# A change to a kernel

A Trainium2 kernel in raw Bass. Each change is traced through the code before it is run; then its result is given, and at the end why.

## The inputs

From the reference program:

~~~python
kernel_name = 'mk_perceiver_d1_seqx_r4_40e0aa'
~~~

The reference program's inputs, by name, type and shape:

~~~text
x: float32 [64, 32, 512]
ctx_512: float32 [64, 257, 128]
L0_xattn_Wq: float32 [2048, 512]
L0_xattn_w_kc_q: float32 [16, 128, 384]
L0_xattn_w_kc_kv: float32 [16, 128, 128]
L0_xattn_W_qr: float32 [16, 384, 64]
L0_xattn_W_kr: float32 [16, 128, 64]
L0_xattn_Wo: float32 [512, 2048]
L0_attn_basis_q: float32 [64, 512]
L0_attn_phase_q: float32 [512, 64]
L0_attn_amp_q: float32 [512, 64]
L0_attn_basis_k: float32 [64, 512]
L0_attn_phase_k: float32 [512, 64]
L0_attn_amp_k: float32 [512, 64]
L0_attn_basis_v: float32 [64, 512]
L0_attn_phase_v: float32 [512, 64]
L0_attn_amp_v: float32 [512, 64]
L0_attn_basis_o: float32 [64, 512]
L0_attn_phase_o: float32 [512, 64]
L0_attn_amp_o: float32 [512, 64]
L0_ffn_amp_w: float32 [512, 512]
L0_ffn_amp_b: float32 [512]
L0_ffn_ph_w: float32 [512, 512]
L0_ffn_ph_b: float32 [512]
L0_ffn_ent_w: float32 [2, 512, 2048]
L0_ffn_ent_b: float32 [2, 2048]
L0_ffn_ent_pw: float32 [2, 2048, 512]
L0_ffn_ent_pb: float32 [2, 512]
L0_ffn_path_w: float32 [2, 2, 512, 512]
L0_ffn_path_b: float32 [2, 2, 512]
L0_ffn_phase: float32 [2, 2, 512]
L0_ffn_ln3_g: float32 [2, 512]
L0_ffn_ln3_b: float32 [2, 512]
L0_ffn_ln4_g: float32 [2, 512]
L0_ffn_ln4_b: float32 [2, 512]
~~~

## The kernel

This version passes the check below. Parts that the changes do not touch are left out, as marked.

~~~python
from contextlib import ExitStack
import numpy as np
import concourse.bass as bass
from concourse import mybir
ALU = mybir.AluOpType
ACT = mybir.ActivationFunctionType
F32 = mybir.dt.float32
F32R = mybir.dt.float32r
AX_X = mybir.AxisListType.X
P = 128
B, S, D = 64, 32, 512
L, DC = 257, 128
H, K = 16, 128
DQ, R = 384, 64
HARM, HD = 64, 32
FE = 2048
TILES = B * S // P
BT = P // S
CD, CQ, CF = D // P, DQ // P, FE // P
SG = 8
NSG = S // SG
HG = 4
EPS = 1e-5
PI = float(np.pi)
W_Q, W_KCQ, W_QR, W_QR2, W_KR, W_KV, W_O, W_ALL = np.cumsum([0, D, DQ, CQ * R, CQ * R, P, P, D]).tolist()
def wait(engine, sem, value):
    if isinstance(value, int) and value <= 0:
        return
    engine.wait_ge(sem, value)
def repeat(engine, count, body):
    body(0)
    with engine.Fori(1, count) as i:
        body(i)
def multiply_parts(nc, out, left, right, start, stop):
    nc.tensor.matmul(out, left[0], right[0], start=start, stop=False)
    nc.tensor.matmul(out, left[0], right[1], start=False, stop=False)
    return nc.tensor.matmul(out, left[1], right[0], start=False, stop=stop)
def low_part(nc, low, value, high):
    return nc.vector.tensor_tensor(low, value, high.bitcast(F32), ALU.subtract)
class Chain:
    def __init__(self, engine, sem, per_turn=0):
        self.engine, self.sem, self.per_turn, self.base, self.n = engine, sem, per_turn, 0, 0
    def turn(self, i):
        if not isinstance(i, int) or i > 0:
            assert self.n == self.per_turn, self.n
        self.base, self.n = i * self.per_turn, 0
    def __call__(self, instruction):
        self.n += 1
        instruction.then_inc(self.sem, 1)
        self.engine.wait_ge(self.sem, self.base + self.n)
def normalise_input(nc, x, x_t, ident, eps):
    with ExitStack() as ctx:
        sb = lambda n, s: ctx.enter_context(nc.sbuf_tensor(n, s, F32))
        sem = lambda n: ctx.enter_context(nc.semaphore(n))
# ... lines 55 to 59 left out
        flipped = ctx.enter_context(nc.psum_tensor("a_flipped", [P, 2, D], F32))
# ... lines 61 to 66 left out
        def _(sp):
            def body(i):
                for u in range(4):
                    wait(sp, normed, 4 * i + u - 3)
                    sp.dma_start(xin[:, u], x_tiles[bass.ds(4 * i + u, 1)].rearrange("t p d -> p (t d)")).then_inc(x_loaded[u], 16)
            repeat(sp, TILES // 4, body)
        @block.vector
        def _(dve):
            chain = Chain(dve, chained, 5)
            def body(i):
# ... lines 77 to 87 left out
                dve.wait_ge(normed, 4 * i + 4)
            repeat(dve, TILES // 4, body)
        @block.tensor
        def _(pe):
            def body(i):
                for u in range(4):
                    pe.wait_ge(normed, 4 * i + u + 1)
                    wait(pe, stored, 4 * i + u - 1)
                    for c in range(CD):
                        last = nc.tensor.transpose(flipped[:, u % 2, c * P:(c + 1) * P], xn[:, u, c * P:(c + 1) * P], ident[:])
                    last.then_inc(turned, 1)
            repeat(pe, TILES // 4, body)
        @block.scalar
        def _(act):
            def body(i):
# ... lines 103 to 109 left out
                for u in range(4):
                    act.wait_ge(turned, 4 * i + u + 1)
                    nc.scalar.activation(
                        x_t[:, :, :, bass.ds((4 * i + u) * BT, BT)].rearrange("p c s b -> p c b s"),
                        flipped[:, u % 2].rearrange("p (c b s) -> p c b s", c=CD, b=BT), ACT.Copy).then_inc(stored, 1)
            repeat(act, TILES // 4, body)
def query_path(nc, packed, rope_q, x_t, w_vo_dram, q_dram):
    with ExitStack() as ctx:
        sb = lambda n, s: ctx.enter_context(nc.sbuf_tensor(n, s, F32))
        sem = lambda n: ctx.enter_context(nc.semaphore(n))
# ... lines 120 to 128 left out
        ps = ctx.enter_context(nc.psum_tensor("b_ps", [P, 8, D], F32))
# ... lines 130 to 138 left out
        STEPS = HG * NSG
        TURNS = H // HG
        LAST = TURNS * STEPS
# ... lines 142 to 144 left out
        def a_count(i, hh, g):
            return (NSG + 1) * (HG * i + hh) + g + 1
        @block.sync
        def _(sp):
            def load(i, hh):
                wait(sp, qc_done, NSG * (HG * (i - 1) + hh + 1))
                sp.dma_start(w[:, hh], packed[bass.ds(HG * i + hh, 1)].rearrange("h p n -> p (h n)")).then_inc(w_loaded[hh], 16)
            def store(i, pair):
                sp.wait_ge(qc_stored, STEPS * i + (pair + 1) * STEPS // 2)
                sp.dma_start(q_out[:, :, bass.ds((2 * i + pair) * HG // 2 * S, HG // 2 * S)],
                             staged[:, pair].rearrange("p b h s -> p b (h s)")).then_inc(staged_out[pair], 16)
            def store_weights(i, hh):
                sp.wait_ge(a_stored, a_count(i, hh, NSG))
                sp.dma_start(w_vo_dram[:, bass.ds(HG * i + hh, 1)].rearrange("p h n -> p (h n)"), w_vo[:, hh % 2]).then_inc(w_vo_out[hh % 2], 16)
# ... lines 159 to 174 left out
        def rotated(engine, out, hh, g, column, which):
            weight = w[:, hh, column:column + CQ * R].rearrange("p (c r) -> p c r", c=CQ).unsqueeze(2)
            angle = table[:, which, :, g * SG:(g + 1) * SG].unsqueeze(3)
            shape = [P, CQ, SG, R]
            return engine.tensor_tensor(out, weight.to_broadcast(shape), angle.to_broadcast(shape), ALU.mult)
        @block.gpsimd
        def _(pool):
            pool.wait_ge(table_loaded, 16)
            def body(i):
                for hh, g, m in turn_steps:
                    n = STEPS * i + m
                    if g == 0:
                        pool.wait_ge(w_loaded[hh], 16 * (i + 1))
                    wait(pool, rot_ready, n - 1)
                    rotated(nc.gpsimd, sin_part[:, m % 2], hh, g, W_QR2, 1).then_inc(sin_ready, 1)
            repeat(pool, TURNS, body)
# ... lines 191 to 193 left out
            def store_m(n, slot):
                dve.wait_ge(m_done, n + 1)
                wait(dve, qr_done, n - 1)
                nc.vector.tensor_copy(m_sb[:, slot], ps[:, 2 + slot]).then_inc(m_stored, 1)
            def store_qc(n, m):
                hh, g = (m % STEPS) // NSG, m % NSG
                dve.wait_ge(qc_done, n + 1)
                out = staged[:, hh // 2, :, hh % 2, g * SG:(g + 1) * SG].rearrange("p b s -> p s b")
                nc.vector.tensor_copy(out, ps[:, 6 + m % 2].rearrange("p (s b) -> p s b", s=SG)).then_inc(qc_stored, 1)
# ... lines 203 to 218 left out
                        store_qc(n - 3, m - 3)
            repeat(dve, TURNS, body)
            store_m(LAST - 1, (STEPS - 1) % 2)
            for lag in (3, 2, 1):
                store_qc(LAST - lag, STEPS - lag)
        @block.tensor
        def _(pe):
            def project_query(i, hh, g):
                if g == 0:
                    pe.wait_ge(w_loaded[hh], 16 * (i + 1))
                wait(pe, a_stored, a_count(i, hh, g) - 2)
                for c in range(CD):
                    last = nc.tensor.matmul(ps[:, (hh + g) % 2], w[:, hh, W_Q + c * P:W_Q + (c + 1) * P],
                                            x_t[:, c, g * SG:(g + 1) * SG].rearrange("p s b -> p (s b)"),
                                            start=c == 0, stop=c == CD - 1)
                last.then_inc(a_done, 1)
            def product_m(n, m, hh):
                pe.wait_ge(rot_ready, n + 1)
                wait(pe, m_stored, n - 1)
                for c in range(CQ):
                    last = nc.tensor.matmul(ps[:, 2 + m % 2], w[:, hh, W_KCQ + c * P:W_KCQ + (c + 1) * P],
                                            rot[:, m % 2, c].rearrange("p s r -> p (s r)"), start=c == 0, stop=c == CQ - 1)
                last.then_inc(m_done, 1)
            def output_weight(i, hh):
                pe.wait_ge(a_stored, a_count(i, hh, NSG) - 2)
                nc.tensor.matmul(ps[:, (hh + NSG) % 2], w[:, hh, W_KV:W_KV + P], w[:, hh, W_O:W_O + D],
                                 start=True, stop=True).then_inc(a_done, 1)
            def reduce_query(n, m, i):
                hh, g = (m % STEPS) // NSG, m % NSG
                pe.wait_ge(m_stored, n + 1)
                pe.wait_ge(a_stored, a_count(i if m >= 0 else i - 1, hh, g))
                wait(pe, qr_stored, n - 1)
                for s in range(SG):
                    last = nc.tensor.matmul(ps[0:R, 4 + m % 2, s * B:(s + 1) * B], m_sb[:, m % 2, s * R:(s + 1) * R],
                                            q_sb[:, m % 2, s * B:(s + 1) * B], start=True, stop=True)
                last.then_inc(qr_done, 1)
            def carry_query(n, m):
                hh = (m % STEPS) // NSG
                pe.wait_ge(qr_stored, n + 1)
                wait(pe, qc_stored, n - 1)
                nc.tensor.matmul(ps[:, 6 + m % 2], w[0:R, hh, W_KR:W_KR + DC], qr_sb[:, m % 2],
                                 start=True, stop=True).then_inc(qc_done, 1)
            def body(i):
                first = isinstance(i, int)
                for hh, g, m in turn_steps:
                    n = STEPS * i + m
                    project_query(i, hh, g)
                    product_m(n, m, hh)
                    if g == NSG - 1:
                        output_weight(i, hh)
                    if m >= 2 or not first:
                        carry_query(n - 2, m - 2)
                    if m >= 1 or not first:
                        reduce_query(n - 1, m - 1, i)
            repeat(pe, TURNS, body)
            carry_query(LAST - 2, STEPS - 2)
            reduce_query(LAST - 1, STEPS - 1, TURNS - 1)
            carry_query(LAST - 1, STEPS - 1)
        @block.scalar
        def _(act):
            def store_qr(n, m):
                act.wait_ge(qr_done, n + 1)
                wait(act, qc_done, n - 1)
                nc.scalar.activation(qr_sb[:, m % 2], ps[0:R, 4 + m % 2], ACT.Copy).then_inc(qr_stored, 1)
            def body(i):
                first = isinstance(i, int)
                for hh, g, m in turn_steps:
                    n = STEPS * i + m
                    act.wait_ge(a_done, a_count(i, hh, g))
                    wait(act, qr_done, n - 1)
                    nc.scalar.activation(q_sb[:, m % 2], ps[:, (hh + g) % 2], ACT.Copy).then_inc(a_stored, 1)
                    if g == NSG - 1:
                        act.wait_ge(a_done, a_count(i, hh, NSG))
                        if hh >= 2 or not first:
                            act.wait_ge(w_vo_out[hh % 2], 16 * (2 * i + hh // 2))
                        nc.scalar.activation(w_vo[:, hh % 2], ps[:, (hh + NSG) % 2], ACT.Copy).then_inc(a_stored, 1)
                    if m >= 1 or not first:
                        store_qr(n - 1, m - 1)
            repeat(act, TURNS, body)
            store_qr(LAST - 1, STEPS - 1)
def cross_attention(nc, cache_t, rope_kv, x, q_dram, w_vo_dram, x1, stat, ident):
    with ExitStack() as ctx:
        sb = lambda n, s, dtype=F32: ctx.enter_context(nc.sbuf_tensor(n, s, dtype))
        pair = lambda n, s: [sb(f"{n}_{part}", s, F32R) for part in ("high", "low")]
        sem = lambda n: ctx.enter_context(nc.semaphore(n))
        CH = H // HG
        STEPS = BT * CH
        table = sb("c_table", [P, 2, L])
        raw = sb("c_raw", [P, BT, L])
        swapped = sb("c_swapped", [P, BT, L])
        part = sb("c_part", [P, 2, L])
        kv_t = sb("c_kv_t", [P, BT, L])
        kv = sb("c_kv", [P, BT, 2, P])
        kv_end = sb("c_kv_end", [1, BT, P])
        q = sb("c_q", [P, BT, H * S])
        peak = sb("c_peak", [P, 4])
        total = sb("c_total", [P, 4])
        inverse = sb("c_inverse", [P, 4])
        e = sb("c_e", [P, 4, L])
        e_t = sb("c_e_t", [P, 2, 2, H * S])
        e_t_end = sb("c_e_t_end", [1, 2, H * S])
        mixed = pair("c_mixed", [P, H, BT, S])
        w_vo = pair("c_w_vo", [P, H, D])
        w_vo_raw = sb("c_w_vo_raw", [P, 4, D])
        scratch = sb("c_scratch", [P, D])
        row_sum, neg_mean, squares = (sb(f"c_{n}", [P, 1]) for n in ("row_sum", "neg_mean", "squares"))
        sc_ps = ctx.enter_context(nc.psum_tensor("c_sc_ps", [P, 2, D], F32))
        et_ps = ctx.enter_context(nc.psum_tensor("c_et_ps", [P, 2, D], F32))
        mix_ps = ctx.enter_context(nc.psum_tensor("c_mix_ps", [P, 2, D], F32))
        out_ps = ctx.enter_context(nc.psum_tensor("c_out_ps", [P, D], F32))
        kv_ps = ctx.enter_context(nc.psum_tensor("c_kv_ps", [P, D], F32))
        table_loaded, x_loaded = sem("c_table_loaded"), sem("c_x_loaded")
        q_loaded = [sem(f"c_q_loaded{u}") for u in range(BT)]
        raw_loaded = [sem(f"c_raw_loaded{u}") for u in range(BT)]
        rotated_, kv_turned, kv_stored, pool_chained = sem("c_rotated"), sem("c_kv_turned"), sem("c_kv_stored"), sem("c_pool_chained")
        scored, peaked, exped, normed = sem("c_scored"), sem("c_peaked"), sem("c_exped"), sem("c_normed")
        turned, et_stored, mix_done, mix_stored = sem("c_turned"), sem("c_et_stored"), sem("c_mix_done"), sem("c_mix_stored")
        out_done, out_free, dve_chained = sem("c_out_done"), sem("c_out_free"), sem("c_dve_chained")
        w_vo_loaded, w_vo_rounded, w_vo_split, mix_rounded = (
            sem(f"c_{n}") for n in ("w_vo_loaded", "w_vo_rounded", "w_vo_split", "mix_rounded"))
        centred, squared, kept = sem("c_centred"), sem("c_squared"), sem("c_kept")
        CHUNKS = B * CH
        block = ctx.enter_context(nc.Block())
        q_in = q_dram.rearrange("b d h s -> b d (h s)")
        @block.sync
        def _(sp):
            sp.dma_start(table[:], rope_kv).then_inc(table_loaded, 16)
            def body(i):
                for u in range(BT):
                    b = BT * i + u
                    if isinstance(i, int):
                        wait(sp, w_vo_split, u)
                        sp.dma_start(w_vo_raw[:], w_vo_dram[:, 4 * u:4 * u + 4]).then_inc(w_vo_loaded, 16)
                    wait(sp, rotated_, b - BT + 1)
                    at = bass.ds(b, 1)
                    sp.dma_start(raw[:, u], cache_t[at].rearrange("b d l -> d (b l)")).then_inc(raw_loaded[u], 16)
                    half = DC // 2
                    for lo, hi in ((0, half), (half, 0)):
                        sp.dma_start(swapped[lo:lo + half, u], cache_t[at, hi:hi + half].rearrange("b d l -> d (b l)")).then_inc(raw_loaded[u], 16)
                    wait(sp, scored, CH * (b - BT + 1))
                    sp.dma_start(q[:, u], q_in[at].rearrange("b d x -> d (b x)")).then_inc(q_loaded[u], 16)
                    if isinstance(i, int) and u == 0:
                        sp.dma_start(x1[:], x.rearrange("(t p) d -> p t d", p=P)).then_inc(x_loaded, 16)
            repeat(sp, TILES, body)
        @block.gpsimd
        def _(pool):
            pool.wait_ge(table_loaded, 16)
            def body(i):
                for u in range(BT):
                    b = BT * i + u
                    pool.wait_ge(raw_loaded[u], 48 * (i + 1))
                    nc.gpsimd.tensor_tensor(part[:, 0], raw[:, u], table[:, 0], ALU.mult).then_inc(pool_chained, 1)
                    nc.gpsimd.tensor_tensor(part[:, 1], swapped[:, u], table[:, 1], ALU.mult).then_inc(pool_chained, 1)
                    pool.wait_ge(pool_chained, 2 * b + 2)
                    wait(pool, scored, CH * (b - BT + 1))
                    wait(pool, kv_turned, b - BT + 1)
                    nc.gpsimd.tensor_tensor(kv_t[:, u], part[:, 0], part[:, 1], ALU.add).then_inc(rotated_, 1)
                    pool.wait_ge(rotated_, b + 1)
            repeat(pool, TILES, body)
        @block.vector
        def _(dve):
            def find_peak(n, j):
                dve.wait_ge(scored, n + 1)
                wait(dve, exped, n - 3)
                nc.vector.tensor_reduce(peak[:, j % 4:j % 4 + 1], sc_ps[:, j % 2, 0:L], AX_X, ALU.max,
                                        negate=True).then_inc(peaked, 1)
            def normalise(n, j):
                k = j % 4
                dve.wait_ge(exped, n + 1)
                nc.vector.reciprocal(inverse[:, k:k + 1], total[:, k:k + 1]).then_inc(dve_chained, 1)
                dve.wait_ge(dve_chained, n + 1)
                nc.vector.tensor_scalar(e[:, k], e[:, k], inverse[:, k:k + 1], None, ALU.mult).then_inc(normed, 1)
            def store_mixed(t, u):
                dve.wait_ge(mix_rounded, BT * t + u + 1)
                low_part(nc, mixed[1][:, :, u], mix_ps[:, u % 2].rearrange("p (h s) -> p h s", h=H), mixed[0][:, :, u]).then_inc(mix_stored, 1)
            def add_out(t):
                dve.wait_ge(out_done, t + 1)
                row = x1[:, bass.ds(t, 1)].rearrange("p t d -> p (t d)")
                nc.vector.scalar_tensor_tensor(row, out_ps[:], 1.0, row, ALU.mult, ALU.add, accum_out=row_sum[:]).then_inc(out_free, 1)
                dve.wait_ge(out_free, t + 2)
                nc.vector.tensor_scalar(neg_mean[:], row_sum[:], -1.0 / D, None, ALU.mult).then_inc(centred, 1)
            def keep_moments(t):
                dve.wait_ge(squared, t + 1)
                nc.vector.tensor_copy(stat[:, 0, bass.ds(t, 1)], neg_mean[:])
                nc.vector.tensor_copy(stat[:, 1, bass.ds(t, 1)], squares[:]).then_inc(kept, 1)
            def body(i):
                first = isinstance(i, int)
                for j in range(STEPS):
                    n = STEPS * i + j
                    find_peak(n, j)
                    if j or not first:
                        normalise(n - 1, j - 1)
                    if j in stores:
                        back, u = stores[j]
                        if not (first and back):
                            store_mixed(i - back, u)
                    if j == 13 and not first:
                        add_out(i - 1)
                    if j == 15 and not first:
                        keep_moments(i - 1)
            stores = {13: (0, 0), 14: (0, 1), 1: (1, 2), 5: (1, 3)}
            dve.wait_ge(x_loaded, 16)
            dve.sem_inc(out_free, 1)
            dve.sem_inc(kept, 1)
            for k in range(H // 4):
                dve.wait_ge(w_vo_rounded, k + 1)
                low_part(nc, w_vo[1][:, 4 * k:4 * k + 4], w_vo_raw[:], w_vo[0][:, 4 * k:4 * k + 4]).then_inc(w_vo_split, 1)
            repeat(dve, TILES, body)
            normalise(CHUNKS - 1, STEPS - 1)
            store_mixed(TILES - 1, BT - 2)
            store_mixed(TILES - 1, BT - 1)
            add_out(TILES - 1)
            keep_moments(TILES - 1)
        @block.scalar
        def _(act):
            def exponential(n, j):
                k = j % 4
                act.wait_ge(peaked, n + 1)
                wait(act, turned, n - 3)
                nc.scalar.activation(e[:, k], sc_ps[:, j % 2, 0:L], ACT.Exp, bias=peak[:, k:k + 1],
                                     accum_out=total[:, k:k + 1]).then_inc(exped, 1)
            def store_turned(n, b, j):
                u, c = (j // CH) % 2, j % CH
                act.wait_ge(turned, n + 1)
                if c == 0:
                    wait(act, mix_done, b - 1)
                nc.scalar.activation(e_t[:, u, :, c * P:(c + 1) * P], et_ps[:, j % 2, 0:2 * P].rearrange("p (k x) -> p k x", k=2), ACT.Copy)
                nc.scalar.activation(e_t_end[:, u, c * P:(c + 1) * P], et_ps[0:1, j % 2, 2 * P:3 * P], ACT.Copy).then_inc(et_stored, 1)
            def square_row(t):
                act.wait_ge(centred, t + 1)
                act.wait_ge(kept, t + 1)
                row = x1[:, bass.ds(t, 1)].rearrange("p t d -> p (t d)")
                nc.scalar.activation(scratch[:], row, ACT.Square, bias=neg_mean[:], accum_out=squares[:]).then_inc(squared, 1)
            def store_kv(b, u):
                act.wait_ge(kv_turned, b + 1)
                wait(act, mix_done, b - BT + 1)
                nc.scalar.activation(kv[:, u], kv_ps[:, 0:2 * P].rearrange("p (k x) -> p k x", k=2), ACT.Copy)
                nc.scalar.activation(kv_end[:, u], kv_ps[0:1, 2 * P:3 * P], ACT.Copy).then_inc(kv_stored, 1)
            def round_mixed(t, u):
                act.wait_ge(mix_done, BT * t + u + 1)
                if u == 0:
                    wait(act, out_done, t)
                nc.scalar.activation(mixed[0][:, :, u], mix_ps[:, u % 2].rearrange("p (h s) -> p h s", h=H), ACT.Copy).then_inc(mix_rounded, 1)
            for k in range(H // 4):
                act.wait_ge(w_vo_loaded, 16 * (k + 1))
                nc.scalar.activation(w_vo[0][:, 4 * k:4 * k + 4], w_vo_raw[:], ACT.Copy).then_inc(w_vo_rounded, 1)
            def body(i):
                first = isinstance(i, int)
                for j in range(STEPS):
                    n, u = STEPS * i + j, j // CH
                    exponential(n, j)
                    if j >= 2 or not first:
                        store_turned(n - 2, BT * i + (j - 2) // CH, (j - 2) % STEPS)
                    if j % CH == 1:
                        store_kv(BT * i + u, u)
                    if j in rounds:
                        back, u = rounds[j]
                        if not (first and back):
                            round_mixed(i - back, u)
                    if j == 14 and not first:
                        square_row(i - 1)
            rounds = {12: (0, 0), 13: (0, 1), 15: (0, 2), 3: (1, 3)}
            repeat(act, TILES, body)
            store_turned(CHUNKS - 2, B - 1, STEPS - 2)
            store_turned(CHUNKS - 1, B - 1, STEPS - 1)
            round_mixed(TILES - 1, BT - 1)
            square_row(TILES - 1)
        @block.tensor
        def _(pe):
            def score(n, b, t, j):
                u, c = j // CH, j % CH
                if c == 0:
                    pe.wait_ge(q_loaded[u], 16 * (t + 1))
                    pe.wait_ge(rotated_, b + 1)
                wait(pe, exped, n - 1)
                nc.tensor.matmul(sc_ps[:, j % 2, 0:L], q[:, u, c * P:(c + 1) * P], kv_t[:, u],
                                 start=True, stop=True).then_inc(scored, 1)
            def turn_kv(b, u):
                pe.wait_ge(rotated_, b + 1)
                wait(pe, kv_stored, b)
                for k in range(2):
                    nc.tensor.transpose(kv_ps[:, k * P:(k + 1) * P], kv_t[:, u, k * P:(k + 1) * P], ident[:])
                nc.tensor.transpose(kv_ps[0:1, 2 * P:3 * P], kv_t[:, u, 2 * P:L], ident[:]).then_inc(kv_turned, 1)
            def turn_weights(n, j):
                pe.wait_ge(normed, n + 1)
                wait(pe, et_stored, n - 1)
                for k in range(2):
                    nc.tensor.transpose(et_ps[:, j % 2, k * P:(k + 1) * P], e[:, j % 4, k * P:(k + 1) * P], ident[:])
                nc.tensor.transpose(et_ps[0:1, j % 2, 2 * P:3 * P], e[:, j % 4, 2 * P:L], ident[:]).then_inc(turned, 1)
            def mix(b, u):
                pe.wait_ge(et_stored, CH * (b + 1))
                pe.wait_ge(kv_stored, b + 1)
                wait(pe, mix_stored, b - 1)
                out = mix_ps[:, u % 2]
                for k in range(2):
                    nc.tensor.matmul(out, kv[:, u, k], e_t[:, u % 2, k], start=k == 0, stop=False)
                nc.tensor.matmul(out, kv_end[:, u], e_t_end[:, u % 2], start=False, stop=True).then_inc(mix_done, 1)
            def project(t, heads):
                if heads[0] == 0:
                    pe.wait_ge(w_vo_split, H // 4)
                    pe.wait_ge(mix_stored, BT * (t + 1))
                    pe.wait_ge(out_free, t + 1)
                for h in heads:
                    last = multiply_parts(nc, out_ps[:], [a[:, h].rearrange("p b s -> p (b s)") for a in mixed],
                                          [w[:, h] for w in w_vo], h == 0, h == H - 1)
                if heads[-1] == H - 1:
                    last.then_inc(out_done, 1)
            shares = {5: range(0, 3), 7: range(3, 6), 8: range(6, 9), 9: range(9, 12), 11: range(12, H)}
            def body(i, first=False, final=False):
                for j in range(STEPS):
                    n, u = STEPS * i + j, j // CH
                    if not (final and j >= STEPS - 2):
                        ahead = (j + 2) % STEPS
                        t = i + (j + 2) // STEPS
                        score(n + 2, BT * t + ahead // CH, t, ahead)
                    if j % CH == 0:
                        turn_kv(BT * i + u, u)
                    if j in shares and not first:
                        project(i - 1, shares[j])
                    if j % CH == 2 and (j > CH or not first):
                        mix(BT * i + u - 1, (u - 1) % BT)
                    if j or not first:
                        turn_weights(n - 1, (j - 1) % STEPS)
            score(0, 0, 0, 0)
            score(1, 0, 0, 1)
            body(0, first=True)
            with pe.Fori(1, TILES - 1) as i:
                body(i)
            body(TILES - 1, final=True)
            turn_weights(CHUNKS - 1, STEPS - 1)
            mix(B - 1, BT - 1)
            project(TILES - 1, range(H))
def root_deviations(nc, stat, eps, name):
    with nc.semaphore(f"{name}_rooted") as rooted, nc.semaphore(f"{name}_inverted") as inverted, nc.Block() as block:
        @block.scalar
        def _(act):
            nc.scalar.activation(stat[:, 1], stat[:, 1], ACT.Sqrt, bias=eps[:], scale=1.0 / D).then_inc(rooted, 1)
        @block.vector
        def _(dve):
            dve.wait_ge(rooted, 1)
            nc.vector.reciprocal(stat[:, 1], stat[:, 1]).then_inc(inverted, 1)
            dve.wait_ge(inverted, 1)
MAGIC = 1.5 * 2.0 ** 23
TURN_HI = 6.28125
TURN_LO = 2 * PI - TURN_HI
def head_of(hh):
    chunk, k = divmod(hh, HG)
    return 8 * (chunk // 2) + 2 * k + chunk % 2
def holo_weights(nc, amp_nat, phase_nat, basis_t, basis_o, amp_o, phase_o, half_pi, basis, score_w, value_w, out_w):
    with ExitStack() as ctx:
        sb = lambda n, s: ctx.enter_context(nc.sbuf_tensor(n, s, F32))
        sem = lambda n: ctx.enter_context(nc.semaphore(n))
        NAT, OUT = CD * 3 * HARM, D
        amp = sb("h_amp", [P, NAT + OUT])
        phase = sb("h_phase", [P, NAT + OUT])
        turns = sb("h_turns", [P, NAT + OUT])
        bo = sb("h_bo", [P, CD, HARM])
        ps = ctx.enter_context(nc.psum_tensor("h_ps", [P, 8, 512], F32))
        loaded, cleared, stepped, cosined, weighed, multiplied, kept = (
            sem(f"h_{n}") for n in ("loaded", "cleared", "stepped", "cosined", "weighed", "multiplied", "kept"))
        block = ctx.enter_context(nc.Block())
        @block.sync
        def _(sp):
            sp.dma_start(phase[:, 0:NAT], phase_nat.rearrange("p t i -> p (t i)")).then_inc(loaded, 16)
            sp.wait_ge(cleared, 1)
            sp.dma_start(phase[0:HARM, NAT:], phase_o).then_inc(loaded, 16)
            sp.dma_start(amp[:, 0:NAT], amp_nat.rearrange("p t i -> p (t i)")).then_inc(loaded, 16)
            sp.wait_ge(cleared, 2)
            sp.dma_start(amp[0:HARM, NAT:], amp_o).then_inc(loaded, 16)
            sp.dma_start(bo[:], basis_o).then_inc(loaded, 16)
            sp.dma_start(basis[:], basis_t).then_inc(loaded, 16)
            sp.wait_ge(loaded, 96)
        @block.vector
        def _(dve):
            nc.vector.memset(phase[:, NAT:], 0.0).then_inc(cleared, 1)
            nc.vector.memset(amp[:, NAT:], 0.0).then_inc(cleared, 1)
            dve.wait_ge(loaded, 96)
            dve.wait_ge(cleared, 2)
            steps = (
                lambda: nc.vector.tensor_scalar(turns[:], phase[:], 1.0 / (2 * PI), MAGIC, ALU.mult, ALU.add),
                lambda: nc.vector.tensor_scalar(turns[:], turns[:], MAGIC, None, ALU.subtract),
                lambda: nc.vector.scalar_tensor_tensor(phase[:], turns[:], -TURN_HI, phase[:], ALU.mult, ALU.add),
                lambda: nc.vector.scalar_tensor_tensor(phase[:], turns[:], -TURN_LO, phase[:], ALU.mult, ALU.add),
            )
            for n, step in enumerate(steps):
                step().then_inc(stepped, 1)
                dve.wait_ge(stepped, n + 1)
            dve.wait_ge(cosined, 2)
            nc.vector.tensor_tensor(amp[:], amp[:], phase[:], ALU.mult).then_inc(weighed, 1)
            dve.wait_ge(weighed, 1)
            nc.vector.tensor_copy(out_w[:], amp[0:HARM, NAT:])
            dve.wait_ge(multiplied, 1)
            nc.vector.tensor_scalar(score_w[:].rearrange("p (t r) j -> p r t j", r=4),
                                    ps[0:HARM, 0:4, 0:4 * HARM].rearrange("p r (t j) -> p r t j", t=4),
                                    float(np.float32(1.0) / np.sqrt(np.float32(HD))), None, ALU.mult).then_inc(kept, 1)
            dve.wait_ge(kept, 1)
        @block.scalar
        def _(act):
            act.wait_ge(stepped, 4)
            nc.scalar.activation(phase[:], phase[:], ACT.Abs).then_inc(cosined, 1)
            act.wait_ge(cosined, 1)
            nc.scalar.activation(phase[:], phase[:], ACT.Sin, bias=half_pi[:], scale=-1.0).then_inc(cosined, 1)
            act.wait_ge(multiplied, 2)
            places = value_w[HARM:2 * HARM].rearrange("p (c cp k kp) j -> p c cp k kp j", c=2, cp=2, k=2)
            for r in range(4):
                for c in range(2):
                    nc.scalar.activation(places[:, c, r % 2, :, r // 2],
                                         ps[HARM:2 * HARM, 4 + r, c * 2 * HARM:(c + 1) * 2 * HARM].rearrange("p (k j) -> p k j", k=2), ACT.Copy)
        @block.tensor
        def _(pe):
            pe.wait_ge(weighed, 1)
            weights = amp[:, 0:NAT].rearrange("p (t w i) -> p t w i", t=CD, w=3)
            def rows(h):
                return slice(h % 4 * HD, h % 4 * HD + HD), h // 4
            for h in range(16):
                at, t = rows(h)
                last = nc.tensor.matmul(ps[0:HARM, h % 4, t * HARM:(t + 1) * HARM], weights[at, t, 0], weights[at, t, 1],
                                        start=True, stop=True)
            last.then_inc(multiplied, 1)
            for hh in range(16):
                h, c, k = head_of(hh), hh // 8, hh % 4 // 2
                at, t = rows(h)
                last = nc.tensor.matmul(ps[HARM:2 * HARM, 4 + h % 4, (2 * c + k) * HARM:(2 * c + k + 1) * HARM], weights[at, t, 2], bo[at, t],
                                        start=True, stop=True)
            last.then_inc(multiplied, 1)
def self_attention(nc, x1, stat, basis, score_w, value_w, out_w, ident):
    with ExitStack() as ctx:
        sb = lambda n, s: ctx.enter_context(nc.sbuf_tensor(n, s, F32))
        sem = lambda n: ctx.enter_context(nc.semaphore(n))
        HH = 16
        xn = sb("d_xn", [P, 2, D])
        xn_t = sb("d_xn_t", [P, CD, P])
        reduced = sb("d_reduced", [P, 2, 2, P])
        u_sb = sb("d_u", [P, 2, BT, HG, S])
        shifted = sb("d_shifted", [P, 2, HH, S])
        e = sb("d_e", [P, 2, HH, S])
        peak, total, inverse = (sb(f"d_{n}", [P, 2, HH]) for n in ("peak", "total", "inverse"))
        e_t = sb("d_e_t", [P, HH, P])
        z_sb = sb("d_z", [P, HH, HARM])
        ro_sb = sb("d_ro", [HARM, P])
        scratch = sb("d_scratch", [P, D])
        row_sum, neg_mean, squares = (sb(f"d_{n}", [P, 1]) for n in ("row_sum", "neg_mean", "squares"))
        ps = ctx.enter_context(nc.psum_tensor("d_ps", [P, 8, D], F32))
        T_BANK, R_BANK, U_BANK, S_BANK, P_BANK, Z_BANK = 0, 1, 2, 4, 5, 6
        fetched, normed, turned, turned_out = sem("d_fetched"), sem("d_normed"), sem("d_turned"), sem("d_turned_out")
        reduced_done, reduced_out = sem("d_reduced_done"), sem("d_reduced_out")
        u_done, u_out_a, u_out_d = sem("d_u_done"), sem("d_u_out_a"), sem("d_u_out_d")
        scored, peaked, shifted_out, exped, summed, inverted, weighed = (
            sem(f"d_{n}") for n in ("scored", "peaked", "shifted_out", "exped", "summed", "inverted", "weighed"))
        e_turned, e_out_a, e_out_d = sem("d_e_turned"), sem("d_e_out_a"), sem("d_e_out_d")
        z_done, z_out_a, z_out_d = sem("d_z_done"), sem("d_z_out_a"), sem("d_z_out_d")
        ro_done, ro_out, out_done, added = sem("d_ro_done"), sem("d_ro_out"), sem("d_out_done"), sem("d_added")
        centred, squared, kept, cleared = sem("d_centred"), sem("d_squared"), sem("d_kept"), sem("d_cleared")
        half_scored = sem("d_half_scored")
        TURNS = TILES // 2
        block = ctx.enter_context(nc.Block())
        def row_of(t):
            return x1[:, bass.ds(t, 1)].rearrange("p t d -> p (t d)")
        def copy_blocks(engine, batches):
            for b in batches:
                at = slice(b * S, (b + 1) * S)
                out, in_ = e_t[at, :, at], ps[at, P_BANK].rearrange("p (h s) -> p h s", h=HH)
                last = nc.vector.tensor_copy(out, in_) if engine == "dve" else nc.scalar.activation(out, in_, ACT.Copy)
            return last
        @block.gpsimd
        def _(pool):
            nc.gpsimd.memset(e_t[:], 0.0).then_inc(cleared, 1)
            def body(i):
                for v in range(2):
                    t = 2 * i + v
                    wait(pool, turned, t - 1)
                    nc.gpsimd.tensor_tensor(xn[:, v], row_of(t), stat[:, 0, bass.ds(t, 1)].to_broadcast([P, D]), ALU.add).then_inc(fetched, 1)
                    pool.wait_ge(fetched, t + 1)
                    nc.gpsimd.tensor_tensor(xn[:, v], xn[:, v], stat[:, 1, bass.ds(t, 1)].to_broadcast([P, D]), ALU.mult).then_inc(normed, 1)
            repeat(pool, TURNS, body)
        @block.tensor
        def _(pe):
            def turn_input(t, v):
                pe.wait_ge(normed, t + 1)
                wait(pe, turned_out, t)
                for c in range(CD):
                    last = nc.tensor.transpose(ps[:, T_BANK, c * P:(c + 1) * P], xn[:, v, c * P:(c + 1) * P], ident[:])
                last.then_inc(turned, 1)
            def reduce_input(t, v):
                pe.wait_ge(turned_out, t + 1)
                wait(pe, reduced_out, t)
                wait(pe, ro_out, t - 1)
                for m in range(2):
                    for c in range(CD):
                        last = nc.tensor.matmul(ps[:, R_BANK, m * P:(m + 1) * P], basis[:, c, m * P:(m + 1) * P], xn_t[:, c],
                                                start=c == 0, stop=c == CD - 1)
                last.then_inc(reduced_done, 1)
            def score_weights(t, v):
                pe.wait_ge(reduced_out, t + 1)
                wait(pe, u_out_a, t)
                wait(pe, u_out_d, t)
                for g in range(2):
                    for k in range(HG):
                        h = 8 * g + 2 * k
                        last = nc.tensor.matmul(ps[:, U_BANK + g, k * P:(k + 1) * P], score_w[:, h:h + 2].rearrange("p h j -> p (h j)"),
                                                reduced[0:HARM, v, 0], start=True, stop=True)
                last.then_inc(u_done, 1)
# ... lines 721 to 734 left out
            def value_weights(t, v):
                wait(pe, z_out_a, t)
                wait(pe, z_out_d, t)
                for g in range(2):
                    last = nc.tensor.matmul(ps[:, Z_BANK + g], reduced[HARM:2 * HARM, v, 0],
                                            value_w[HARM:2 * HARM, 8 * g:8 * g + 8].rearrange("p h j -> p (h j)"), start=True, stop=True)
                last.then_inc(z_done, 1)
            def turn_weights(t, v):
                pe.wait_ge(weighed, t + 1)
                wait(pe, added, t)
                for c in range(HG):
                    last = nc.tensor.transpose(ps[:, P_BANK, c * P:(c + 1) * P],
                                               e[:, v, 4 * c:4 * c + 4].rearrange("p b s -> p (b s)"), ident[:])
                last.then_inc(e_turned, 1)
            def mix(t):
                for done in (e_out_a, e_out_d, z_out_a, z_out_d):
                    pe.wait_ge(done, t + 1)
                for h in range(HH):
                    last = nc.tensor.matmul(ps[0:HARM, R_BANK, 2 * P:3 * P], z_sb[:, h], e_t[:, h], start=h == 0, stop=h == HH - 1)
                last.then_inc(ro_done, 1)
            def project(t):
                pe.wait_ge(ro_out, t + 1)
                nc.tensor.matmul(ps[:, P_BANK], ro_sb[:], out_w[:], start=True, stop=True).then_inc(out_done, 1)
# ... lines 758 to 776 left out
            with pe.Fori(1, TURNS) as i:
                step(2 * i, 0)
                step(2 * i + 1, 1)
            step(TILES, 0, last=True)
        @block.vector
        def _(dve):
            def shift(t, v):
                scores = ps[:, S_BANK].rearrange("p (h s) -> p h s", h=HH)
                dve.wait_ge(scored, t + 1)
                nc.vector.tensor_reduce(peak[:, v], scores, AX_X, ALU.max).then_inc(peaked, 1)
                dve.wait_ge(peaked, t + 1)
                nc.vector.tensor_tensor(shifted[:, v], scores, peak[:, v].unsqueeze(2).to_broadcast([P, HH, S]),
                                        ALU.subtract).then_inc(shifted_out, 1)
            def weigh(t, v):
                dve.wait_ge(exped, t + 1)
                nc.vector.tensor_reduce(total[:, v], e[:, v], AX_X, ALU.add).then_inc(summed, 1)
                dve.wait_ge(summed, t + 1)
                nc.vector.reciprocal(inverse[:, v], total[:, v]).then_inc(inverted, 1)
                dve.wait_ge(inverted, t + 1)
                nc.vector.tensor_tensor(e[:, v], e[:, v], inverse[:, v].unsqueeze(2).to_broadcast([P, HH, S]), ALU.mult).then_inc(weighed, 1)
# ... lines 797 to 821 left out
            with dve.Fori(1, TURNS) as i:
                step(2 * i, 0)
                step(2 * i + 1, 1)
            step(TILES, 0, last=True)
        @block.scalar
        def _(act):
# ... lines 828 to 860 left out
            with act.Fori(1, TURNS) as i:
                step(2 * i, 0)
                step(2 * i + 1, 1)
            step(TILES, 0, last=True)
def fold_weights(nc, ent_in, ent_out, path, columns, rows, half_pi, ident, folded, bias, out_norm):
    LAYERS, PW, QUARTERS = 2, 2, 4
    PB, PH = LAYERS, LAYERS + LAYERS * PW
    with ExitStack() as ctx:
        sb = lambda n, s: ctx.enter_context(nc.sbuf_tensor(n, s, F32))
        sem = lambda n: ctx.enter_context(nc.semaphore(n))
        NR = LAYERS + 2 * LAYERS * PW + 2
# ... lines 872 to 880 left out
        ps = ctx.enter_context(nc.psum_tensor("f_ps", [P, CD, D], F32))
        bias_ps = ctx.enter_context(nc.psum_tensor("f_bias_ps", [P, D], F32))
# ... lines 883 to 888 left out
        KQ = CF // QUARTERS
        GAIN, OFFSET, ENT_B = 0, 4 * CD, 8 * CD
        MODS = slice(PH, PH + LAYERS * PW)
# ... lines 892 to 911 left out
        def _(pool):
            nc.gpsimd.memset(ones[:], 1.0).then_inc(pool_chained, 1)
            pool.wait_ge(modulated, 1)
            for l in range(LAYERS):
                pool.wait_ge(paths_loaded, 16 * (l + 1))
                for p in range(PW):
                    mod = row[:, PH + l * PW + p].unsqueeze(1).to_broadcast([P, CD, D])
                    nc.gpsimd.tensor_tensor(paths[:, p], paths[:, p], mod, ALU.mult).then_inc(pool_chained, 1)
                pool.wait_ge(pool_chained, 1 + 3 * l + 2)
                pool.wait_ge(split, CD * (2 * l + 1))
                nc.gpsimd.tensor_tensor(raw[:], paths[:, 0], paths[:, 1], ALU.add).then_inc(pool_chained, 1)
# ... lines 923 to 958 left out
            def link(instruction):
                count[0] += 1
                instruction.then_inc(chained, 1)
                dve.wait_ge(chained, count[0])
# ... lines 963 to 1013 left out
def feed_forward(nc, x2, stat, gate_w, gate_b, folded, bias, out_norm, eps, half_pi, ident, out):
    with ExitStack() as ctx:
        sb = lambda n, s, dtype=F32: ctx.enter_context(nc.sbuf_tensor(n, s, dtype))
        pair = lambda n, s: [sb(f"{n}_{part}", s, F32R) for part in ("high", "low")]
        sem = lambda n: ctx.enter_context(nc.semaphore(n))
        G, STEPS = 4, 4
        UNITS, TURNS = G * STEPS, TILES // G
        T = G * P
# ... lines 1022 to 1032 left out
        turn_ps = ctx.enter_context(nc.psum_tensor("e_turn_ps", [P, 2, D], F32))
        mm_ps = ctx.enter_context(nc.psum_tensor("e_mm_ps", [P, 4, D], F32))
# ... lines 1035 to 1045 left out
        MM = UNITS - G
        def row_of(t):
            return x2[:, bass.ds(t, 1)].rearrange("p t d -> p (t d)")
        @block.sync
        def _(sp):
            sp.dma_start(angle[:], gate_w[:, 0]).then_inc(loaded, 16)
            sp.dma_start(sigma[:], gate_w[:, 1]).then_inc(loaded, 16)
            sp.dma_start(gb[:], gate_b).then_inc(loaded, 16)
            def body(i):
                sp.wait_ge(summed, G * (i + 1))
                sp.dma_start(out_tiles[bass.ds(i, 1)].rearrange("i p u d -> p (i u) d"), y[:]).then_inc(stored, 16)
            repeat(sp, TURNS, body)
            sp.wait_ge(stored, 16 * TURNS)
# ... lines 1059 to 1076 left out
        RING = 2 * CD + UNITS
        @block.tensor
        def _(pe):
            def turn_input(t, u):
                pe.wait_ge(normed, t + 1)
                wait(pe, x_split, t - 1)
                for c in range(CD):
                    last = nc.tensor.transpose(turn_ps[:, u % 2, c * P:(c + 1) * P], xn[:, u, c * P:(c + 1) * P], ident[:])
                last.then_inc(x_turned, 1)
# ... lines 1086 to 1098 left out
            def gate(i, r):
                free_bank(i, r)
                which, f = divmod(r, CD)
                for c in range(CD):
                    last = multiply_parts(nc, mm_ps[:, r % 4], [w[:, which, c, f * P:(f + 1) * P] for w in weights],
                                          [a[:, c] for a in xn_t], c == 0, c == CD - 1)
                last.then_inc(gated, 1)
            def multiply(i, q):
                j, u = divmod(q, G)
                if q == 0:
                    pe.wait_ge(h_split, CD * (i + 1))
                if j:
                    pe.wait_ge(y_split, MM * i + q - G + 1)
                free_bank(i, 2 * CD + q)
                for c in range(CD):
                    last = multiply_parts(nc, mm_ps[:, q % 4], [a[:, c, u * P:(u + 1) * P] for a in h_t],
                                          [w[:, j, c] for w in folded], c == 0, c == CD - 1)
                last.then_inc(multiplied, 1)
            def turn_y(i, q):
                pe.wait_ge(y_normed, UNITS * i + q + 1)
                if q >= 2:
                    pe.wait_ge(y_split, MM * i + q - 1)
                for c in range(CD):
                    last = nc.tensor.transpose(turn_ps[:, q % 2, c * P:(c + 1) * P], y[:, q % G, c * P:(c + 1) * P], ident[:])
                last.then_inc(y_turned, 1)
            pe.wait_ge(weights_split, 2)
            def body(i):
                for u in range(G):
                    turn_input(G * i + u, u)
                pe.wait_ge(x_split, G * (i + 1))
                for r in range(2 * CD):
                    gate(i, r)
                for q in range(UNITS):
                    multiply(i, q)
                    if 2 <= q < MM + 2:
                        turn_y(i, q - 2)
# ... lines 1135 to 1176 left out
            def store_turned(i, q):
                j, u = divmod(q, G)
                act.wait_ge(y_turned, MM * i + q + 1)
                act.wait_ge(multiplied, UNITS * i + q + 1)
                nc.scalar.activation(h_t[0][:, :, u * P:(u + 1) * P], turn_ps[:, q % 2].rearrange("p (c x) -> p c x", c=CD), ACT.Copy).then_inc(y_out, 1)
# ... lines 1182 to 1184 left out
            def take(i, q):
                j, u = divmod(q, G)
                n = UNITS * i + q
                dve.wait_ge(multiplied, n + 1)
                if q >= G:
                    dve.wait_ge(y_turned, MM * i + q - G + 1)
                else:
                    wait(dve, stored, 16 * i)
                nc.vector.scalar_tensor_tensor(y[:, u], mm_ps[:, q % 4], 1.0, bias[:, j], ALU.mult, ALU.add, accum_out=total[:, u:u + 1]).then_inc(biased, 1)
                dve.wait_ge(biased, n + 1)
                nc.vector.tensor_scalar(neg_mean[:, u:u + 1], total[:, u:u + 1], -1.0 / D, None, ALU.mult).then_inc(centred, 1)
            def normalise(i, q):
                u, n = q % G, UNITS * i + q
                dve.wait_ge(rooted, n + 1)
                nc.vector.reciprocal(rstd[:, u:u + 1], deviation[:, u:u + 1]).then_inc(inverted, 1)
                dve.wait_ge(inverted, n + 1)
                nc.vector.tensor_scalar(y[:, u], y[:, u], neg_mean[:, u:u + 1], rstd[:, u:u + 1], ALU.add, ALU.mult).then_inc(y_normed, 1)
            def split_turned(i, q):
                u = q % G
                at = slice(u * P, (u + 1) * P)
                dve.wait_ge(y_out, MM * i + q + 1)
                low_part(nc, h_t[1][:, :, at], turn_ps[:, q % 2].rearrange("p (c x) -> p c x", c=CD), h_t[0][:, :, at]).then_inc(y_split, 1)
# ... lines 1207 to 1233 left out
def perceiver_block(nc, x, cache_t, packed, rope_q, rope_kv, amp_nat, phase_nat, basis_t, basis_o, amp_o, phase_o,
                    ent_in, ent_out, path, columns, rows, gate_w, gate_b, out):
    q_dram = nc.dram_tensor("carried_queries", (B, DC, H, S), F32, kind="Internal").ap()
    w_vo_dram = nc.dram_tensor("output_weights", (P, H, D), F32, kind="Internal").ap()
    with ExitStack() as ctx:
        sb = lambda n, s: ctx.enter_context(nc.sbuf_tensor(n, s, F32))
        ident = sb("ident", [P, P])
        stat = sb("stat", [P, 2, TILES])
        eps = sb("eps", [P, 1])
        half_pi = sb("half_pi", [P, 1])
        ready = ctx.enter_context(nc.semaphore("ident_ready"))
        with nc.Block() as block:
            @block.gpsimd
            def _(pool):
                nc.gpsimd.memset(ident[:], 0.0).then_inc(ready, 1)
                nc.gpsimd.memset(eps[:], EPS).then_inc(ready, 1)
                nc.gpsimd.memset(half_pi[:], PI / 2).then_inc(ready, 1)
                pool.wait_ge(ready, 3)
                nc.gpsimd.affine_select(out=ident[:], in_=ident[:], compare_op=ALU.not_equal, fill=1.0,
                                        base=0, pattern=[[-1, P]], channel_multiplier=1).then_inc(ready, 1)
                pool.wait_ge(ready, 4)
        with nc.sbuf_tensor("x_t", [P, CD, S, B], F32) as x_t:
            normalise_input(nc, x, x_t, ident, eps)
            query_path(nc, packed, rope_q, x_t, w_vo_dram, q_dram)
        x1 = sb("x1", [P, TILES, D])
        cross_attention(nc, cache_t, rope_kv, x, q_dram, w_vo_dram, x1, stat, ident)
        root_deviations(nc, stat, eps, "x1")
        with ExitStack() as scope:
            basis, score_w, value_w, out_w = (scope.enter_context(nc.sbuf_tensor(n, shape, F32)) for n, shape in (
# ... lines 1263 to 1266 left out
        folded = [ctx.enter_context(nc.sbuf_tensor(f"folded_{part}", [P, 4, CD, D], F32R)) for part in ("high", "low")]
# ... lines 1268 to 1270 left out
def rope_tables(length, dim):
    inv = (1.0 / 10000.0 ** (np.arange(0, dim, 2, dtype=np.float32) / np.float32(dim))).astype(np.float32)
    f = np.arange(length, dtype=np.float32)[:, None] * inv[None, :]
    sin = np.repeat(np.sin(f.astype(np.float64)).astype(np.float32), 2, axis=-1)
    cos = np.repeat(np.cos(f.astype(np.float64)).astype(np.float32), 2, axis=-1)
    return sin, cos
def kernel(**inputs):
# ... lines 1278 to 1320 left out
    args = [nc.dram_tensor(name, a.shape, mybir.dt.from_np(a.dtype), kind="ExternalInput").ap() for name, a in arrays.items()]
    out = nc.dram_tensor("out", (B * S, D), F32, kind="ExternalOutput").ap()
# ... lines 1323 to 1326 left out
~~~

## The check

Each version is built for the chip and then run in the instruction-level simulator with its race detector on. The run must end, and the outputs must be finite and agree with the reference within bounds. A version can fail by a data race, a semaphore race, a deadlock, NaN or inf, wrong values, a read of memory that it has not written, or a refusal by the build. The simulator fills memory that was never written with NaN and refuses most reads of bytes that still belong to an earlier tile.

## Change 1, to the kernel above

~~~diff
--- before.py
+++ after.py
@@ -416,7 +416,7 @@
                         add_out(i - 1)
                     if j == 15 and not first:
                         keep_moments(i - 1)
-            stores = {13: (0, 0), 14: (0, 1), 1: (1, 2), 5: (1, 3)}
+            stores = {13: (0, 0), 15: (0, 1), 1: (1, 2), 5: (1, 3)}
             dve.wait_ge(x_loaded, 16)
             dve.sem_inc(out_free, 1)
             dve.sem_inc(kept, 1)
@@ -477,10 +477,11 @@
                             round_mixed(i - back, u)
                     if j == 14 and not first:
                         square_row(i - 1)
-            rounds = {12: (0, 0), 13: (0, 1), 15: (0, 2), 3: (1, 3)}
+            rounds = {12: (0, 0), 14: (0, 1), 0: (1, 2), 4: (1, 3)}
             repeat(act, TILES, body)
             store_turned(CHUNKS - 2, B - 1, STEPS - 2)
             store_turned(CHUNKS - 1, B - 1, STEPS - 1)
+            round_mixed(TILES - 1, BT - 2)
             round_mixed(TILES - 1, BT - 1)
             square_row(TILES - 1)
         @block.tensor
~~~

### Trace

1. Hunk 1: DVE `stores` moves `(0, 1)` from j=14 to j=15. It touches `mix_ps` bank 1, `mixed[1][:, :, 1]` and `mix_stored`.
Hunk 2: ACT `rounds` moves u=1 from j=13 to 14, u=2 from j=15 to j=0 of the next turn, and u=3 from j=3 to 4. It touches both `mix_ps` banks, `mixed[0]` and `mix_rounded`.
Hunk 2, tail: `round_mixed(TILES - 1, BT - 2)` is added on ACT before the `BT - 1` one.

2. Counts. STEPS=16, CH=4, BT=4, TILES=16. Turn 0 skips entries with back=1, so ACT rounds u=0 (j=12) and u=1 (j=14). Turn 1 rounds tile 0's u=2 at j=0, u=3 at j=4, then tile 1's u=0 and u=1. Turn 15 ends with 15*4+2 = 62 increments; the tail gives 63 and 64. `mix_rounded` therefore rises in the order that `dve.wait_ge(mix_rounded, BT * t + u + 1)` expects. DVE stores u=0 at 13, u=1 at 15, u=2 at next 1, u=3 at next 5, and its tail stores the last two: 64 in all. Nothing is duplicated or missing.

3. Does moving the u=1 store block PE? `mix` is issued at PE j=6, 10, 14 and next j=2. Its wait is `wait(pe, mix_stored, b - 1)`. For tile i, u=2 (j=14) wants 4i+1, which is store u=0 at DVE j=13. That store wants round u=0 at ACT j=12, which wants `mix` u=0 from PE j=6 and `out_done` i from PE j=11. All lie before PE j=14. For u=3 (PE j=2 of turn i+1) it wants 4i+2, the moved store at DVE j=15 of turn i. That store wants ACT j=14, whose `mix_done` 4i+2 comes from PE j=10. No cycle here.

4. Are the other waits around ACT j=14 and DVE j=15 met? ACT `exponential(14)` needs `peaked` from DVE j=14. `store_turned(12)` needs PE j=13's `turn_weights(12)`, which needs `normalise(12)` at DVE j=13. DVE j=15 needs `scored` for step 15 (PE j=13) and `exped` for step 14, signalled at ACT j=14 before the round. `square_row(i - 1)` follows the round and needs `centred` from DVE j=13. Each producer precedes its waiter.

5. Round u=2 at ACT j=0 needs `mix_done` 4(i-1)+3 from PE j=14 of the previous turn. That mix needs `et_stored` 16(i-1)+12, given by `store_turned` of step 11 at ACT j=13, and `kv_stored` from ACT j=9. Both precede. DVE j=1 then takes store u=2; `normalise(0)` ahead of it needs only `exponential(0)`, issued before the round.

6. Round u=3 at ACT j=4 needs `mix` from PE j=2. That mix needs `et_stored` 16i, from `store_turned` of the previous step 15 at ACT j=1. Before the round, ACT j=4 needs `turned` for step 2 from PE j=3. PE then stops at j=5 in `project` on `pe.wait_ge(mix_stored, BT * (t + 1))`, value 4i. DVE j=5 needs score 5 (PE j=3), `exped` for step 4 (ACT j=4) and this round. None depends on PE beyond j=4. PE j=4's `score` of step 6 needs `exponential(4)`, issued on ACT before the round. The project wait clears.

7. PSUM: can the later reads meet a writer or the other reader? The Trainium skill's PSUM page says two engines on one bank and quadrant collide, reads included. Bank 0: ACT round u=0, then DVE store u=0 after `mix_rounded`, then PE mix u=2 after `mix_stored` 4i+1. Bank 1: round u=1, store u=1, then mix u=3 after 4i+2. The next tile's u=0 mix at PE j=6 wants `mix_stored` 4i-1 for its b=4i, which is tile i-1's store u=2 at DVE j=1. Its u=1 mix at j=10 wants 4i, store u=3. The b-1 threshold covers each moved access.

8. SBUF: could a delayed round overwrite `mixed[0]` during a projection? Tile t's rounds u=1..3 follow u=0, which waits `out_done` t, so project(t-1) is complete. Project(t) starts only at `mix_stored` 4(t+1), after every round and low part. The next tile's round u=0 waits `out_done` t+1. Slice `mixed[1]` is written behind the matching `mix_rounded` wait, hence also after that release.

9. `e_t` and `kv` reuse rests on `mix_done`. ACT j=2 wants `mix_done` 4i-1 (previous PE j=14) and ACT j=6 wants 4i (PE j=2); PE's mix u=3 there needs only store u=1 from the previous turn. `store_kv` at j=13 wants 4i. The moved rounds come after no wait they must themselves release.

10. Tail: ACT first runs `store_turned` for 254 and 255, which give `et_stored` 256. PE's `mix(B - 1, 3)` wants that and `mix_stored` 62, supplied by DVE j=15 of turn 15. The added round wants `mix_done` 63 from PE j=14 in the final body. DVE `normalise(255)` precedes its stores, so `turned` 256 is reachable. Project(15) then wants 64, which the tail supplies. The loop variable `u` rebound in `rounds` is reset next j, and `store_kv` runs before it.

11. No fault found. The riskiest new ordering is store u=1 at DVE j=15 against mix u=3 in bank 1 at the next PE j=2; `wait(pe, mix_stored, b - 1)` closes it. The left-out lines do not decide this. The forecast is that outputs stay unchanged and the run ends.

Verdict before the run: it passes the check (chance of passing: 96 in 100).

### Result

The version passed the check.

## Why change 1 passed

A near version deadlocked:

~~~text
DeadlockException: Deadlock detected!
simulate(): machine quiescent with 10 timeline(s) still parked — deadlock:
  The program has branches, so an instruction said to be still to come may never run.
  Core 0: DVE is stuck at I-2823 (TensorTensor, kernel.py:39): c_mix_rounded (Sem160) is 63 and must be >= 64. Everything found on this core that adds to it has run; ACT I-3157 (Activation, kernel.py:461) is the last in program order.
  Core 0: PE is stuck at I-3831 (EventSemaphore, just before kernel.py:35): c_mix_stored (Sem153) is 63 and must be >= 64. DVE I-2823 (TensorTensor, kernel.py:39) would add 1, but DVE is stuck at it.
[cut]
~~~

From that version to this one:

~~~diff
--- before.py
+++ after.py
@@ -482,4 +482,5 @@
             store_turned(CHUNKS - 2, B - 1, STEPS - 2)
             store_turned(CHUNKS - 1, B - 1, STEPS - 1)
+            round_mixed(TILES - 1, BT - 2)
             round_mixed(TILES - 1, BT - 1)
             square_row(TILES - 1)
~~~

The easiest place to break is the end of the software pipeline. In the body, `0: (1, 2), 4: (1, 3)` rounds a tile's u=2 and u=3 one turn late. Turn 0 therefore gives two increments of `mix_rounded` and turns 1 to 15 give four each: 62. The last tile's two remaining rounds must come after `repeat(act, TILES, body)`. `round_mixed(TILES - 1, BT - 2)` makes 63 and the next line 64, which is what the two `store_mixed` calls after the DVE loop await.

The near version differs only by lacking that line. Its single tail round, u=3, brings the count to 63. By the code, the DVE store of u=2 waits for 63, so the wrong round lets it through. The store of u=3 then finds "c_mix_rounded (Sem160) is 63 and must be >= 64", with every incrementer already run. `mix_stored` stays at 63, so PE waits in `project(TILES - 1, range(H))` for `BT * (t + 1)` = 64.

The deciding rule comes from the code: all of a semaphore's increments, per-turn and tail ones included, must at least reach the consumer's last threshold. The message confirms it. Inside the loop, `wait(pe, mix_stored, b - 1)` still orders each later reuse of a `mix_ps` bank after its store.

The trace in hindsight. The forecast was right. Steps 2 and 10 decided it: 15*4+2 = 62, then 63 and 64 from the tail, against two DVE tail stores. Step 9 has one false phrase: "needs only store u=1 from the previous turn". `mix(4i-1)` also waits for `et_stored` 16i and `kv_stored` 4i; both are supplied earlier (ACT j=1 of turn i and j=13 of turn i-1), so its conclusion stands. The other numbers recount correctly. Step 11 ranks the bank 1 reuse as riskiest, while the near run shows the tail round was the fragile place; steps 2 and 10 had closed it. The pass settles the no-cycle doubts of steps 3 to 6 in the simulator; timing on a chip was not run. No step rested on a left-out line.

To carry over. When a software-pipelined step moves into the next turn on one engine, count its semaphore's increments over first turn, middle turns and tail against the consumer's last wait, and check that each threshold is met by the matching item rather than a later one.
